# A change to a kernel

A Trainium2 kernel in raw Bass. Each change is traced through the code before it is run; then its result is given, and at the end why.

## The inputs

From the reference program:

~~~python
kernel_name = 'mk_conv_preact_d4_conv_nchw256_r4_36ddb8'
~~~

The reference program's inputs, by name, type and shape:

~~~text
x: float32 [32, 64, 56, 56]
L0_conv_W1: float32 [64, 64, 3, 3]
L0_conv_b1: float32 [64]
L0_conv_g1: float32 [64]
L0_conv_bb1: float32 [64]
L0_conv_W2: float32 [64, 64, 3, 3]
L0_conv_b2: float32 [64]
L0_conv_g2: float32 [64]
L0_conv_bb2: float32 [64]
L1_conv_bn1_g: float32 [64]
L1_conv_bn1_b: float32 [64]
L1_conv_bn1_m: float32 [64]
L1_conv_bn1_v: float32 [64]
L1_conv_conv1_w: float32 [64, 64, 3, 3]
L1_conv_bn2_g: float32 [64]
L1_conv_bn2_b: float32 [64]
L1_conv_bn2_m: float32 [64]
L1_conv_bn2_v: float32 [64]
L1_conv_conv2_w: float32 [64, 64, 3, 3]
L1_conv_threshold: float32 [1]
L2_conv_w1: float32 [32, 32, 3, 3]
L2_conv_w2: float32 [32, 32, 3, 3]
L2_conv_g1: float32 [32]
L2_conv_b1: float32 [32]
L2_conv_g2: float32 [64]
L2_conv_b2: float32 [64]
L2_conv_g3: float32 [32]
L2_conv_b3: float32 [32]
L3_conv_offset_w: float32 [18, 64, 3, 3]
L3_conv_deform_w: float32 [64, 64, 3, 3]
~~~

## The kernel

This version passes the check below. Parts that the changes do not touch are left out, as marked.

~~~python
from contextlib import ExitStack
import numpy as np
import concourse.bass as bass
from concourse import mybir
F32 = mybir.dt.float32
BF16 = mybir.dt.bfloat16
U32 = mybir.dt.uint32
ALU = mybir.AluOpType
ACT = mybir.ActivationFunctionType
AX_X = mybir.AxisListType.X
B, C, H, W = 32, 64, 56, 56
P = 128
# ... lines 13 to 19 left out
TAPS = 9
# ... lines 21 to 33 left out
SLOTS = 7
GROUPS = PX_TILES // SLOTS
# ... lines 36 to 40 left out
def need(eng, sem, value):
    if not (isinstance(value, int) and value <= 0):
        eng.wait_ge(sem, value)
def pause(eng, sem, value, passed):
    if not (isinstance(value, int) and value <= 0):
        eng.wait_ge(sem, value)
        eng.sem_inc(passed, 1)
class Chain:
    def __init__(self, eng, sem, turn, steps):
        self.eng, self.sem, self.base, self.n, self.steps = eng, sem, turn * steps, 0, steps
    def then(self, ins):
        ins.then_inc(self.sem, 1)
        self.n += 1
        self.eng.wait_ge(self.sem, self.base + self.n)
# ... lines 55 to 68 left out
def make_parts(dve, sem, turn, factor, whole, rest, middle, parts, ready):
    c = Chain(dve, sem, turn, 5)
# ... lines 71 to 77 left out
def make_quad_parts(dve, sem, turn, factor, whole, high, rest, middle, masks, parts, ready):
    c = Chain(dve, sem, turn, 4)
# ... lines 80 to 131 left out
class Scope:
# ... lines 133 to 142 left out
    def sem(self, name):
        self.sems.append(self.nc.alloc_semaphore(self.prefix + name))
        return self.sems[-1]
def setup_phase(nc, io, k):
    with ExitStack() as stack:
# ... lines 148 to 160 left out
        loaded, q_zeroed = s.sem("loaded"), s.sem("q_zeroed")
        v_step, a_step, pe_step = s.sem("v_step"), s.sem("a_step"), s.sem("pe_step")
# ... lines 163 to 278 left out
def l0_conv_phase(nc, k, first):
# ... lines 280 to 283 left out
    with ExitStack() as stack:
# ... lines 285 to 305 left out
        x_in, zeroed, x_stat, g_sum, g_ready, sd_ready = (
            s.sem(n) for n in ("x_in", "zeroed", "x_stat", "g_sum", "g_ready", "sd_ready"))
        tile_ready, sq_ready, sq2_ready, sums_a, gn_step = (
            s.sem(n) for n in ("tile_ready", "sq_ready", "sq2_ready", "sums_a", "gn_step"))
        fa_v, fa_a, factor_a, spread_a, v_written = (
            s.sem(n) for n in ("fa_v", "fa_a", "factor_a", "spread_a", "v_written"))
        conv_done, u_ready, sums_b, fb_v, fb_a, factor_b, spread_b, out_ready, stats, stored = (
            s.sem(n) for n in ("conv_done", "u_ready", "sums_b", "fb_v", "fb_a", "factor_b", "spread_b",
                               "out_ready", "stats", "stored"))
        end_v, end_a, end_pe, last_factor = (s.sem(n) for n in ("end_v", "end_a", "end_pe", "last_factor"))
        blank, filled, passed = (s.sem(n) for n in ("blank", "filled", "passed"))
        parts_a_step, parts_b_step = s.sem("parts_a_step"), s.sem("parts_b_step")
# ... lines 318 to 674 left out
def mixed_phase(nc, k):
    with ExitStack() as stack:
# ... lines 677 to 698 left out
        (v2_in, x_in, g0_ready, wt_ready, sqw, xn_ready, sqx, crossed, a_sums, a2_v, a2_a, ab_ready,
# ... lines 700 to 703 left out
         covs, l_stored, end_v, end_a, end_pe) = (
            s.sem(n) for n in (
# ... lines 706 to 712 left out
        parts_w_step, parts_y_step, parts_last_factor, w_parts = (
            s.sem(n) for n in ("parts_w_step", "parts_y_step", "parts_last_factor", "w_parts"))
# ... lines 715 to 725 left out
        with nc.Block() as block:
# ... lines 727 to 966 left out
            def _(dve):
                def stats(st, mv, sem, i):
                    pause(dve, sem, 2 * i + 1, passed)
                    dve.bn_aggr(mv[:, :], st[:, :]).then_inc(sem, 1)
# ... lines 971 to 1162 left out
def sign_conv_phase(nc, k):
    with ExitStack() as stack:
# ... lines 1165 to 1174 left out
        x2_in, l_in, z_ready, x3_stored = ([s.sem(f"{n}{b}") for b in range(2)]
                                           for n in ("x2_in", "l_in", "z_ready", "x3_stored"))
        bordered, co_step, signed, x3_ready, conv, uc_ready, l2_ready, l2_stored, stats = (
            s.sem(n) for n in ("bordered", "co_step", "signed", "x3_ready", "conv", "uc_ready", "l2_ready",
                               "l2_stored", "stats"))
        end_v, end_a, end_pe = s.sem("end_v"), s.sem("end_a"), s.sem("end_pe")
# ... lines 1181 to 1283 left out
                def normalise(m, b):
                    dve.wait_ge(z_ready[b], m + 1)
                    dve.wait_ge(l_in[b], m * 16 + 16)
                    need(dve, x3_stored[b], m * (8 * 16))
                    need(dve, signed, m * 2)
                    dve.scalar_tensor_tensor(x3[b][:, :], lt[b][:, :], k.bn3[:, 1:2], zt[b][:, :],
                                             ALU.mult, ALU.add).then_inc(x3_ready, 1)
                def statistics(m, b, j):
                    return dve.bn_stats(k.stats[:, bass.ds(m * (12 * N) + (b * 6 * N + 6 * j), 6)], l2[:, half_chunk(j)])
                def leaky(chunks):
                    def part(m, b):
                        for j in chunks:
                            n = b * N + j
                            dve.wait_ge(uc_ready, m * (2 * N) + (n + 1))
                            if j == 0:
                                need(dve, l2_stored, m * (2 * 4 * 16) + b * 4 * 16)
                            dve.scalar_tensor_tensor(l2[:, half_chunk(j)], uc[:, n % 2, :], 0.01, uc[:, n % 2, :],
                                                     ALU.mult, ALU.max).then_inc(l2_ready, 1)
                            if j:
                                dve.wait_ge(l2_ready, m * (2 * N) + n)
                                statistics(m, b, j - 1)
                        if j == N - 1:
                            dve.wait_ge(l2_ready, m * (2 * N) + (b + 1) * N)
                            statistics(m, b, j).then_inc(stats, 1)
                    return part
                pipeline(dve, ((coefficients, 1), (leaky((0,)), 0), (normalise, 1), (leaky(range(1, N)), 0)))
                dve.wait_ge(stats, PAIRS)
                c = Chain(dve, end_v, 0, 10)
                c.then(dve.bn_aggr(st[:, 0:2], k.stats[:, :]))
                c.then(dve.tensor_tensor(st[:, 2:3], st[:, 0:1], st[:, 0:1], ALU.mult))
                dve.wait_ge(end_pe, 1)
                c.then(dve.tensor_copy(gm[:, 0:3], ps[:, SMALL, 0:3]))
                c.then(dve.tensor_tensor(gm[:, 3:4], gm[:, 1:2], gm[:, 2:3], ALU.add))
                c.then(dve.tensor_tensor(st[:, 3:4], gm[:, 0:1], gm[:, 0:1], ALU.mult))
                c.then(dve.tensor_tensor(gm[:, 4:5], gm[:, 3:4], st[:, 3:4], ALU.subtract))
                dve.wait_ge(end_a, 1)
                c.then(dve.reciprocal(gm[:, 6:7], gm[:, 5:6]))
                c.then(dve.tensor_tensor(k.bn4[:, 0:1], k.prm[:, 19:20], gm[:, 6:7], ALU.mult))
                c.then(dve.tensor_tensor(gm[:, 7:8], gm[:, 0:1], k.bn4[:, 0:1], ALU.mult))
                c.then(dve.tensor_tensor(k.bn4[:, 1:2], k.prm[:, 20:21], gm[:, 7:8], ALU.subtract))
                c.end()
def deform_phase(nc, io, k):
    K3 = PX_TILES * TAPS
    GK = SLOTS * TAPS
    N = NCH
    FIRST, REST = range(4), range(4, N)
    OFF_ROWS = 32 + 2 * TAPS
    STEPS = 16
    with ExitStack() as stack:
        s = Scope(nc, stack, "e_")
        g = s.sb("g", [P, SLOTS, TAPS * CORNERS])
        index_slots = s.sb("index_slots", [P, SLOTS, TAPS], U32)
        index_next, index_now = s.sb("index_next", [P, K3], U32), s.sb("index_now", [P, K3 + GK], U32)
        w_next, w_now = s.sb("w_next", [P, K3 * 4]), s.sb("w_now", [P, K3 * 4])
        corners = s.sb("corners", [P, TAPS, P])
        x3t, tmp = s.sb("x3t", [P, HW]), s.sb("tmp", [P, HW])
        pad = s.sb("pad", [P, PADDED])
        big = s.sb("big", [C, 2 * HW])
        rt = s.sb("rt", [W, 2 * (H + 3) * C])
        base, index_base = s.sb("base", [P, 2 * K3]), s.sb("index_base", [P, K3])
        table_half = s.sb("table_half", [P, 1])
        w_off, w_def = s.sb("w_off", [P, TAPS * C]), s.sb("w_def", [P, TAPS * C])
        st, mv, gm = s.sb("st", [P, 6 * N]), s.sb("mv", [P, 2]), s.sb("gm", [P, 8])
        sty, fin = s.sb("sty", [C, 12 * N]), s.sb("fin", [C, 16])
        coord, floor_, frac = (tmp[:, n * 2 * K3:(n + 1) * 2 * K3] for n in range(3))
        flat = tmp[:, 6 * K3:7 * K3]
        ps = s.ps("ps", [P, 8, 512])
        TURN, OUT, PREP, HALF, WEIGHTS = (0, 1, 2), 3, (4, 5), 6, 7
        SMALL = PREP[1]
        BATCHES = ((0, 4), (4, 8), (8, TAPS))
        padv = pad[:, :].rearrange("p (y x) -> p y x", x=PW)
        (const_in, cleared, x2_in, l4_in, s_in, x3_step, x3_stored, st_s, mm_s, gn_s, sd_s, pad_ready) = (
            s.sem(n) for n in ("const_in", "cleared", "x2_in", "l4_in", "s_in", "x3_step", "x3_stored",
                               "st_s", "mm_s", "gn_s", "sd_s", "pad_ready"))
        (rows_turned, rt_ready, off_conv, off_ready, off_turned, step, index_ready) = (
            s.sem(n) for n in ("rows_turned", "rt_ready", "off_conv", "off_ready", "off_turned",
                               "coord_step", "index_ready"))
        (weighted, added, passed, bank_done, corners_ready, out_done, out_ready) = (
            s.sem(n) for n in ("weighted", "added", "passed", "bank_done", "corners_ready", "out_done", "out_ready"))
        (final_v, final_a, x3_used, switched, table_stored, w_loaded) = (
# ... lines 1364 to 1370 stand in the diff
            for stage in stages:
                stage(0)
            with eng.Fori(0, PAIRS - 1) as p:
                begin(p)
                for n, stage in enumerate(stages):
                    with eng.Fori(n, n + 1) as group:
                        turn(p, group)
                    stage(p + 1)
                with eng.Fori(len(stages), GROUPS) as group:
                    turn(p, group)
                finish(p)
            begin(PAIRS - 1)
            with eng.Fori(0, GROUPS - 1) as group:
                turn(PAIRS - 1, group)
            turn(PAIRS - 1, GROUPS - 1, last=True)
            finish(PAIRS - 1)
        with nc.Block() as block:
            @block.sync
            def _(sp):
                for dst, name in ((base, "c_base"), (index_base, "c_index"), (w_off, "w3_off"), (w_def, "w3_def")):
                    sp.dma_start(dst[:, :], io[name]).then_inc(const_in, 16)
                def prepare(n):
                    row = n * P if isinstance(n, int) else sp.snap(n * P)
                    img = n * 2 if isinstance(n, int) else sp.snap(n * 2)
                    if not isinstance(n, int):
                        pause(sp, step, n * STEPS, passed)
                        pause(sp, x3_stored, n * 16, passed)
                        pause(sp, pad_ready, n, passed)
                        pause(sp, x3_used, (n - 1) * 2, passed)
                    sp.dma_start(x3t[:, :], k.x2[bass.ds(row, P), :]).then_inc(x2_in, 16)
                    for b in range(2):
                        sp.dma_start(tmp[b * C:b * C + 32, :].rearrange("c (q n) -> c q n", q=2),
                                     k.l2[bass.ds(img + b, 1), :, :, :].rearrange("a q c n -> (a c) q n")
                                     ).then_inc(l4_in, 16)
                    row = n * P if isinstance(n, int) else sp.snap(n * P)
                    sp.wait_ge(x3_step, n * 5 + 4)
                    sp.dma_start(tmp[:, :], k.x3s_rows[bass.ds(row, P), :]).then_inc(s_in, 16)
                    sp.wait_ge(x3_step, n * 5 + 5)
                    sp.dma_start(k.x3[bass.ds(row, P), :], x3t[:, :]).then_inc(x3_stored, 16)
                    img = n * 2 % TABLE_IMAGES if isinstance(n, int) else sp.snap((n % 2) * 2)
                    sp.wait_ge(rt_ready, n * (H // 4) + H // 4)
                    for b in range(2):
                        src = bass.AP(tensor=rt, offset=b * (H + 3) * C,
                                      ap=[[2 * (H + 3) * C, W], [C, TY], [1, ENTRY]])
                        dst = k.table[bass.ds(img + b, 1), :, 1:W + 1, :].rearrange("a y x c -> x (a y) c")
                        sp.dma_start(dst, src).then_inc(table_stored, 16)
                def finish(p, last=False):
                    row = p * P if isinstance(p, int) else sp.snap(p * P)
                    pause(sp, step, PAIRS * STEPS if last else p * STEPS + 2 * STEPS, passed)
                    pause(sp, x3_stored, 16 * PAIRS if last else p * 16 + 32, passed)
                    pause(sp, pad_ready, PAIRS if last else p + 2, passed)
                    if last:
                        sp.wait_ge(x3_used, 2 * p)
                    for b, dst in enumerate((x3t, tmp)):
                        sp.dma_start(dst[0:C, :], k.x3[bass.ds(row + b * C, C), :]).then_inc(x3_back[b], 16)
                    row = p * P if isinstance(p, int) else sp.snap(p * P)
                    for b in range(2):
                        sp.wait_ge(x3_used, p * 2 + (b + 1))
                        sp.dma_start(io["out"][bass.ds(row + b * C, C), :],
                                     big[:, b * HW:(b + 1) * HW]).then_inc(stored[b], 16)
                prepare(0)
                with sp.Fori(0, PAIRS - 1) as p:
                    prepare(p + 1)
                    finish(p)
                finish(PAIRS - 1, last=True)
                for b in range(2):
                    sp.wait_ge(stored[b], 16 * PAIRS)
            @block.gpsimd
            def _(pool):
                pool.memset(pad[:, :], 0.0).then_inc(cleared, 1)
                pool.memset(rt[:, :], 0.0).then_inc(cleared, 1)
                table = k.table.rearrange("b y x c -> (b y x c)").rearrange("(n c) -> n c", c=CORNERS)
                def gather(slot):
                    for tap in range(TAPS):
# ... lines 1445 to 1457 stand in the diff
            def _(act):
                def normalise(n):
                    act.wait_ge(gn_s, n * 4 + 2)
                    act.activation(gm[:, 5:6], gm[:, 4:5], ACT.Sqrt, bias=k.eps[:, :]).then_inc(sd_s, 1)
                    act.wait_ge(gn_s, n * 4 + 4)
                    if isinstance(n, int):
                        act.wait_ge(cleared, 2)
                    else:
                        act.wait_ge(off_conv, n * N)
                    act.activation(inner(pad[:, :]), rows_of(x3t[:, :]), ACT.Identity, bias=gm[:, 7:8],
                                   scale=gm[:, 6:7]).then_inc(pad_ready, 1)
                def columns(n):
                    if not isinstance(n, int):
                        act.wait_ge(table_stored, n * 32)
                    by_row = rt[:, :].rearrange("p (i y c) -> p y i c", i=2, c=C)
                    for q in range(H // 4):
                        act.wait_ge(rows_turned, n * (H // 4) + (q + 1))
                        act.activation(by_row[:, 1 + 4 * q:5 + 4 * q, :, :],
                                       ps[0:W, PREP[q % 2], :].rearrange("p (y i c) -> p y i c", y=4, i=2),
                                       ACT.Copy).then_inc(rt_ready, 1)
                def offsets(n, chunks):
                    if chunks[0] == 0:
                        act.wait_ge(x3_stored, n * 16 + 16)
                    for j in chunks:
                        act.wait_ge(off_conv, n * N + (j + 1))
                        act.activation(x3t[0:OFF_ROWS, chunk(j)], ps[0:OFF_ROWS, PREP[j % 2], 0:CH],
                                       ACT.Copy).then_inc(off_ready, 1)
                def begin(p):
                    for b in range(2):
                        need(act, stored[b], p * 16)
                    act.wait_ge(switched, p * 3 + 2)
                def turn(p, group, last=False):
                    r = p * GROUPS + group
                    act.wait_ge(weighted, r * (SLOTS * 6))
                    act.activation(ps[:, WEIGHTS, 0:SLOTS * TAPS * 4],
                                   at(w_now, group * (SLOTS * TAPS * 4), SLOTS * TAPS * 4),
                                   ACT.Copy).then_inc(w_loaded, 1)
                    for slot in range(SLOTS):
                        t = p * PX_TILES + group * SLOTS + slot
                        for bank in range(3):
                            taps = range(4 * bank, min(4 * bank + 4, TAPS))
                            act.wait_ge(bank_done, t * 3 + (bank + 1))
                            if bank == 0:
                                act.wait_ge(out_done, t)
                            act.activation(corners[:, taps[0]:taps[-1] + 1, :],
                                           ps[:, TURN[bank], 0:len(taps) * P].rearrange("p (k x) -> p k x", x=P),
                                           ACT.Copy).then_inc(corners_ready, 1)
                        act.wait_ge(out_done, t + 1)
                        start = group * (SLOTS * P) + slot * P
                        act.activation(at(big, start, P), ps[0:C, OUT, 0:P], ACT.Copy).then_inc(out_ready, 1)
                def finish(p):
                    act.wait_ge(final_v, p * 3 + 2)
                    act.activation(fin[:, 4:6], fin[:, 1:4:2], ACT.Sqrt, scale=HW / (HW - 1.0)).then_inc(final_a, 1)
                    act.wait_ge(final_v, p * 3 + 3)
                    act.activation(fin[:, 8:10], fin[:, 6:8], ACT.Sigmoid).then_inc(final_a, 1)
                around(act, (normalise, columns, lambda n: offsets(n, FIRST), lambda n: offsets(n, REST),
                             lambda n: None), turn, begin, finish)
            @block.tensor
            def _(pe):
                w_o = w_off[:, :].rearrange("p (t o) -> p t o", t=TAPS)
                w_d = w_def[:, :].rearrange("p (t o) -> p t o", t=TAPS)
                pe.wait_ge(const_in, 4 * 16)
                def means(n):
                    pe.wait_ge(st_s, n * 2 + 2)
                    pe.matmul(ps[:, SMALL, 0:2], k.pg[:, :], mv[:, :], start=True, stop=True)
                    pe.matmul(ps[:, SMALL, 2:3], k.pd[:, :], mv[:, 0:1], start=True, stop=True).then_inc(mm_s, 1)
                def columns(n):
                    pe.wait_ge(pad_ready, n + 1)
                    need(pe, step, n * STEPS)
                    for q in range(H // 4):
                        if q >= 2:
                            pe.wait_ge(rt_ready, n * (H // 4) + (q - 1))
                        for y in range(4):
                            mm = pe.matmul(ps[0:W, PREP[q % 2], y * P:(y + 1) * P],
                                           padv[:, 1 + 4 * q + y, 1:W + 1], k.ident[:, :], start=True, stop=True)
                        mm.then_inc(rows_turned, 1)
                def offsets(n, chunks):
                    for j in chunks:
                        if j < 2:
                            pe.wait_ge(rt_ready, n * (H // 4) + H // 4)
# ... lines 1538 to 1543 left out
                def turn_offsets(n):
                    pe.wait_ge(off_ready, n * N + N)
                    for t in range(PX_TILES):
                        half, col = divmod(t, 25)
                        runs = [(b, max(t * P - b * HW, 0), min((t + 1) * P - b * HW, HW)) for b in range(2)]
                        for b, lo, hi in runs:
                            if lo < hi:
                                rows = slice(32 * b, 32 * b + 2 * TAPS)
                                to = b * HW + lo - t * P
                                mm = pe.matmul(ps[to:to + hi - lo, PREP[half], col * 2 * TAPS:(col + 1) * 2 * TAPS],
                                               x3t[rows, lo:hi], k.ident[rows, rows], start=True, stop=True)
                        if t in (24, PX_TILES - 1):
                            mm.then_inc(off_turned, 1)
                def turn(p, group, last=False):
                    for slot in range(SLOTS):
                        t = p * PX_TILES + group * SLOTS + slot
                        pe.wait_ge(corners_ready, t * 3)
                        for tap in range(TAPS):
                            if tap % 4 == 0:
                                pe.wait_ge(added, t * 3 + (tap // 4 + 1))
                            mm = pe.transpose(ps[:, TURN[tap // 4], (tap % 4) * P:(tap % 4 + 1) * P],
                                              g[:, slot, tap * CORNERS:tap * CORNERS + 2 * C], k.ident[:, :])
# ... lines 1566 to 1573 left out
                                           start=(tap == 0), stop=(tap == TAPS - 1))
                        mm.then_inc(out_done, 1)
                none = lambda p: None
                around(pe, (means, columns, lambda n: offsets(n, FIRST), lambda n: offsets(n, REST), turn_offsets),
                       turn, none, none)
            @block.vector
            def _(dve):
                by_tap = lambda buffer, width: buffer.rearrange("p (n w) -> p n w", w=width)
                dve.memset(table_half[:, :], 0.0).then_inc(half_ready, 1)
                dve.wait_ge(half_ready, 1)
                dve.wait_ge(const_in, 4 * 16)
                def normalise(n):
                    dve.wait_ge(x2_in, n * 16 + 16)
                    dve.wait_ge(l4_in, n * 32 + 32)
                    for b in range(2):
                        part = slice(b * C, b * C + 32)
                        for odd in range(2):
                            x3 = x3t[part, :].rearrange("p (y q x) -> p q y x", q=2, x=W)[:, odd]
                            l2 = tmp[part, :].rearrange("p (q y x) -> p q y x", q=2, x=W)[:, odd]
                            dve.scalar_tensor_tensor(x3, l2, k.bn4[part, 0:1], x3, ALU.mult,
                                                     ALU.add).then_inc(x3_step, 1)
                    dve.wait_ge(x3_step, n * 5 + 4)
                    dve.wait_ge(s_in, n * 16 + 16)
                    dve.scalar_tensor_tensor(x3t[:, :], tmp[:, :], k.bn4[:, 1:2], x3t[:, :],
                                             ALU.add, ALU.add).then_inc(x3_step, 1)
                    dve.wait_ge(x3_step, n * 5 + 5)
                    for j in range(N):
                        ins = dve.bn_stats(st[:, 6 * j:6 * j + 6], x3t[:, chunk(j)])
                    ins.then_inc(st_s, 1)
                    pause(dve, st_s, n * 2 + 1, passed)
                    dve.bn_aggr(mv[:, :], st[:, :]).then_inc(st_s, 1)
                    c = Chain(dve, gn_s, n, 4)
                    dve.wait_ge(mm_s, n + 1)
                    c.then(dve.tensor_copy(gm[:, 0:3], ps[:, SMALL, 0:3]))
                    c.then(dve.scalar_tensor_tensor(gm[:, 4:5], gm[:, 2:3], gm[:, 2:3], gm[:, 1:2], ALU.mult, ALU.add))
                    dve.wait_ge(sd_s, n + 1)
                    c.then(dve.reciprocal(gm[:, 6:7], gm[:, 5:6]))
                    dve.scalar_tensor_tensor(gm[:, 7:8], gm[:, 0:1], -1.0, gm[:, 6:7], ALU.mult,
                                             ALU.mult).then_inc(gn_s, 1)
                def positions(n):
                    c = Chain(dve, step, n, STEPS)
                    for half, (lo, hi) in enumerate(((0, 25), (25, PX_TILES))):
                        cols = slice(lo * 2 * TAPS, hi * 2 * TAPS)
                        dve.wait_ge(off_turned, n * 2 + (half + 1))
                        c.then(dve.tensor_tensor(coord[:, cols], ps[:, PREP[half], 0:(hi - lo) * 2 * TAPS],
                                                 base[:, cols], ALU.add))
                    c.then(dve.tensor_scalar(coord, coord, -1.0, float(H), ALU.max, ALU.min))
                    c.then(dve.tensor_scalar(floor_, coord, MAGIC, MAGIC, ALU.add, ALU.subtract))
                    c.then(dve.tensor_tensor(frac, floor_, coord, ALU.is_gt))
                    c.then(dve.tensor_tensor(floor_, floor_, frac, ALU.subtract))
                    c.then(dve.tensor_tensor(frac, coord, floor_, ALU.subtract))
                    c.then(dve.tensor_scalar(coord, frac, -1.0, 1.0, ALU.mult, ALU.add))
                    y0, x0 = by_tap(floor_, 2)[:, :, 0], by_tap(floor_, 2)[:, :, 1]
                    c.then(dve.scalar_tensor_tensor(flat, y0, float(TX), x0, ALU.mult, ALU.add))
                    c.then(dve.tensor_scalar(flat, flat, float(ENTRY), table_half[:, 0:1], ALU.mult, ALU.add))
                    c.then(dve.tensor_tensor(index_next[:, :], flat, index_base[:, :], ALU.add))
                    c.then(dve.tensor_scalar(table_half[:, :], table_half[:, :], -1.0,
                                             float(2 * IMAGE_ENTRIES * ENTRY), ALU.mult, ALU.add))
                    w4 = by_tap(w_next[:, :], 4)
                    for side, xs in enumerate((coord, frac)):
                        for lower, ys in enumerate((coord, frac)):
                            c.then(dve.tensor_tensor(w4[:, :, 2 * side + lower], by_tap(xs, 2)[:, :, 1],
                                                     by_tap(ys, 2)[:, :, 0], ALU.mult))
                    c.end()
                    pause(dve, table_stored, n * 32 + 32, passed)
                    if isinstance(n, int):
                        switch(0)
                        for slot in range(SLOTS):
                            issue(slot, slot * TAPS)
                    else:
                        dve.tensor_copy(index_now[:, K3:K3 + GK], index_next[:, 0:GK]).then_inc(switched, 1)
                        pause(dve, switched, n * 3, passed)
                def issue(slot, start):
                    dve.tensor_copy(index_slots[:, slot, :], at(index_now, start, TAPS)).then_inc(index_ready, 1)
                def switch(turn):
                    dve.tensor_copy(index_now[:, 0:K3], index_next[:, :]).then_inc(switched, 1)
                    dve.tensor_copy(w_now[:, :], w_next[:, :]).then_inc(switched, 1)
                    dve.wait_ge(switched, turn * 3 + 2)
                def turn(p, group, last=False):
                    r = p * GROUPS + group
# ... lines 1654 to 1666 stand in the diff
                            need(dve, added, t * 3 + n)
                            dve.tensor_tensor(half, sides[:, lo:hi, 1, :, :], spread(1), ALU.mult).then_inc(weighted, 1)
                            dve.tensor_tensor(left, left, spread(0), ALU.mult).then_inc(weighted, 1)
                            dve.wait_ge(weighted, t * 6 + (2 * n + 2))
                            dve.tensor_tensor(left, left, half, ALU.add).then_inc(added, 1)
                def finish(p):
                    dve.wait_ge(out_ready, p * PX_TILES + PX_TILES)
                    for j in range(2 * N):
                        ins = dve.bn_stats(sty[:, 6 * j:6 * j + 6], big[:, j * CH:(j + 1) * CH])
                    ins.then_inc(final_v, 1)
                    pause(dve, final_v, p * 3 + 1, passed)
                    c = Chain(dve, final_v, p, 3)
                    c.n = 1
                    dve.bn_aggr(fin[:, 0:2], sty[:, 0:6 * N])
                    c.then(dve.bn_aggr(fin[:, 2:4], sty[:, 6 * N:12 * N]))
                    dve.wait_ge(final_a, p * 2 + 1)
                    c.then(dve.tensor_tensor(fin[:, 6:8], fin[:, 0:4:2], fin[:, 4:6], ALU.add))
                    dve.wait_ge(final_a, p * 2 + 2)
                    for b, x3 in enumerate((x3t, tmp)):
                        dve.wait_ge(x3_back[b], p * 16 + 16)
                        part = big[:, b * HW:(b + 1) * HW]
                        dve.scalar_tensor_tensor(part, part, fin[:, 8 + b:9 + b], x3[0:C, :],
                                                 ALU.mult, ALU.add).then_inc(x3_used, 1)
                    c.end()
                    if not isinstance(p, int):
                        switch(p + 1)
                none = lambda p: None
                around(dve, (normalise, none, none, none, positions), turn, none, finish)
def build(nc, io):
    with ExitStack() as outer, ExitStack() as early:
        k = Kept()
        s = Scope(nc, outer, "k_")
        for name in ("x", "v1", "v2", "x2", "l1", "x3"):
            if name != "x":
                io[name] = nc.dram_tensor(f"{name}_dram", [B * C, HW], F32).ap()
        k.x, k.v1, k.v2, k.x2, k.l1, k.x3 = (io[n] for n in ("x", "v1", "v2", "x2", "l1", "x3"))
        x3s = nc.dram_tensor("x3s_dram", [B * C, HW], F32).ap()
        k.x3s_rows = x3s
        k.x3s = x3s.rearrange("(b i j) n -> b i j n", i=16, j=4)
        k.l2 = nc.dram_tensor("l2_dram", [B, 2, 32, HW // 2], F32).ap()
        k.table = nc.dram_tensor("table_dram", [TABLE_IMAGES, TY, TX, ENTRY], F32).ap()
        k.sel, k.bsel = s.sb("sel", [P, NS * SUMS]), s.sb("bsel", [PART_ROWS, NS * P], BF16)
        k.quad_sel, k.quad_ones = s.sb("quad_sel", [P, ROUNDS * 32]), s.sb("quad_ones", [P, SLICES * P], BF16)
        k.masks = s.sb("masks", [P, 2])
        k.pg, k.pd, k.pa, k.pda, k.p4, k.ident, k.ones_block = (
            s.sb(n, [P, P]) for n in ("pg", "pd", "pa", "pda", "p4", "ident", "ones_block"))
        k.prm = s.sb("prm", [P, len(PARAMS)])
        k.q_bn = s.sb("q_bn", [P, 4])
        k.eps, k.one = s.sb("eps", [P, 1]), s.sb("one", [P, 1])
        k.bn1, k.bn2, k.bn4 = (s.sb(n, [P, 2]) for n in ("bn1", "bn2", "bn4"))
        k.bn3 = s.sb("bn3", [P, 3])
        k.gn0, k.gn2 = s.sb("gn0", [P, 2 * PAIRS]), s.sb("gn2", [P, 2 * PAIRS])
        k.stats = s.sb("stats", [P, 6 * NCH * PAIRS])
        e = Scope(nc, early, "w_")
        k.q1, k.q2 = e.sb("q1", [P, TAPS * P], BF16), e.sb("q2", [P, TAPS * P], BF16)
        k.s1, k.s2 = ([e.sb(f"s{m}_{n}", [P, taps * P], BF16) for n in range(3)]
                      for m, taps in ((1, TAPS), (2, PAIR_TAPS)))
        with ExitStack() as first:
            f = Scope(nc, first, "w_")
            k.w01, k.w02 = f.sb("w01", [P, TAPS * C]), f.sb("w02", [P, TAPS * C])
            setup_phase(nc, io, k)
            l0_conv_phase(nc, k, True)
            l0_conv_phase(nc, k, False)
        mixed_phase(nc, k)
        sign_conv_phase(nc, k)
        early.close()
        deform_phase(nc, io, k)
def raw_channel(j):
    return (j % 2) * 32 + j // 2
def layouts(inputs):
    a = {name: np.asarray(v) for name, v in inputs.items()}
    out = {"x": a["x"].reshape(B * C, HW)}
    def twice(w):
        full = np.zeros((2, C, TAPS, 2, C), np.float32)
        for b in range(2):
            full[b, :, :, b, :] = w
        return full.reshape(P, TAPS * P)
    def both_rows(w):
        full = np.zeros((2, C, 4, 3, 2, 2, 32), np.float32)
        for b in range(2):
# ... lines 1747 to 1813 left out
    group = same & (c[:, None] // 2 == c[None, :] // 2)
    channel = c[:, None] == c[None, :]
    eye = np.eye(P, dtype=np.float32)
    out["c_pg"] = np.where(group, 0.5, 0.0).astype(np.float32)
    out["c_pd"] = np.where(group, eye - 0.5, 0.0).astype(np.float32)
# ... lines 1819 to 1828 left out
    tap = np.arange(TAPS)[None, None, :]
# ... lines 1830 to 1848 left out
~~~

## The check

Each version is built for the chip and then run in the instruction-level simulator with its race detector on. The run must end, and the outputs must be finite and agree with the reference within bounds. A version can fail by a data race, a semaphore race, a deadlock, NaN or inf, wrong values, a read of memory that it has not written, or a refusal by the build. The simulator fills memory that was never written with NaN and refuses most reads of bytes that still belong to an earlier tile.

## Change 1, to the kernel above

~~~diff
--- before.py
+++ after.py
@@ -1364,7 +1364,7 @@
             s.sem(n) for n in ("final_v", "final_a", "x3_used", "switched", "table_stored", "w_loaded"))
         half_ready = s.sem("half_ready")
         x3_back, stored = ([s.sem(f"{n}{b}") for b in range(2)] for n in ("x3_back", "stored"))
-        gathered = [s.sem(f"gathered{n}") for n in range(SLOTS)]
+        gathered, last_gathered = ([s.sem(f"{name}{n}") for n in range(SLOTS)] for name in ("gathered", "last_gathered"))
         def at(buffer, start, width):
             return buffer[:, start:start + width] if isinstance(start, int) else buffer[:, bass.ds(start, width)]
         def around(eng, stages, turn, begin, finish):
@@ -1445,13 +1445,16 @@
                         pool.indirect_dma_start(
                             out=g[:, slot, tap * CORNERS:(tap + 1) * CORNERS], out_offset=None, in_=table,
                             in_offset=bass.IndirectOffsetOnAxis(ap=index_slots[:, slot, tap:tap + 1], axis=1),
-                        ).then_inc(gathered[slot], 16)
+                        ).then_inc((gathered if tap < TAPS - 1 else last_gathered)[slot], 16)
                 for slot in range(SLOTS):
                     pool.wait_ge(index_ready, slot + 1)
+                    if slot:
+                        pool.wait_ge(gathered[slot - 1], 16 * (TAPS - 1))
                     gather(slot)
                 with pool.Fori(1, PAIRS * GROUPS) as r:
                     for slot in range(SLOTS):
                         pool.wait_ge(bank_done, (r - 1) * (3 * SLOTS) + (3 * slot + 3))
+                        pool.wait_ge(gathered[(slot - 1) % SLOTS], r * (16 * (TAPS - 1)) + (16 * (TAPS - 1) if slot else 0))
                         pause(pool, index_ready, r * SLOTS + (slot + 1), passed)
                         gather(slot)
             @block.scalar
@@ -1654,13 +1657,15 @@
                     dve.wait_ge(w_loaded, r + 1)
                     for slot in range(SLOTS):
                         t = r * SLOTS + slot
-                        dve.wait_ge(gathered[slot], r * (16 * TAPS) + 16 * TAPS)
-                        if not last:
-                            issue(slot, group * GK + (GK + slot * TAPS))
+                        dve.wait_ge(gathered[slot], r * (16 * (TAPS - 1)) + 16 * (TAPS - 1))
                         sides = g[:, slot, :].rearrange("p (k s n c) -> p k s n c", s=2, n=2, c=C)
                         w4 = ps[:, WEIGHTS, slot * TAPS * 4:(slot + 1) * TAPS * 4].rearrange(
                             "p (k s n) -> p k s n", s=2, n=2)
                         for n, (lo, hi) in enumerate(BATCHES):
+                            if hi == TAPS:
+                                dve.wait_ge(last_gathered[slot], r * 16 + 16)
+                                if not last:
+                                    issue(slot, group * GK + (GK + slot * TAPS))
                             left = sides[:, lo:hi, 0, :, :]
                             half = ps[:, HALF, 0:(hi - lo) * 2 * C].rearrange("p (k n c) -> p k n c", n=2, c=C)
                             spread = lambda side: w4[:, lo:hi, side, :].unsqueeze(3).broadcast_to([P, hi - lo, 2, C])
~~~

### Trace

1. Hunks in order.
 (a) `gathered` becomes two lists of seven semaphores, `gathered` and `last_gathered`.
 (b) `gather(slot)` increments `gathered[slot]` for taps 0..7 and `last_gathered[slot]` for tap 8.
 (c) The Pool queue gains a wait on the previous slot's `gathered`, in the first round and in the loop.
 (d) The DVE `turn` waits for 128 per round on `gathered[slot]`. The wait on `last_gathered[slot]` and the `issue` call move into the third batch. Buffers concerned: `g`, `index_slots`, `index_now`. No shape, PSUM bank or SBUF size changes.

2. Names and counts. The expression `([s.sem(f"{name}{n}") for n in range(SLOTS)] for name in ("gathered", "last_gathered"))` yields two lists and unpacks into two names. The semaphore names are gathered0..6 and last_gathered0..6, all distinct. This phase's semaphores are 12 + 7 + 7 + 6 + 1 + 4 + 7 = 44 before and 51 after. The Trainium skill's big-picture page gives 256 per core. How the scope releases earlier phases' semaphores is left out, but seven more is a small addition.

3. The geometry. H·W = 3136 and a pair of images gives 6272 pixels, so 49 tiles of 128. With SLOTS = 7 there are 7 groups per pair, and 32 images make 16 pairs, so 112 rounds. TAPS = 9, so 8 gathers go to `gathered[slot]` per round, 8·16 = 128, and one to `last_gathered[slot]`, 16. At the end `gathered[slot]` is 112·128 = 14336, below the old 16128.

4. Can the DVE wait pass too early? The DMA page warns that several DMAs in flight on one semaphore make intermediate values meaningless. Round 0: the wait is 128, and only eight gathers, each adding 16, can have incremented that semaphore, so 128 means all eight. Could round 1's gathers contribute? They follow `pause(pool, index_ready, r * SLOTS + (slot + 1), passed)`, which for r = 1, slot 0 wants 8. `positions(0)` supplies 7 and the eighth comes from DVE's `issue(0, ...)` in round 0, which is after both DVE waits for slot 0. A middle round, r = 50: the wait is 6400 + 128 = 6528, and round 51's gather for that slot needs `issue` of round 50. The total is met only by full sets. For `last_gathered`, round r wants 16r + 16 and only one DMA per round adds to it, so the same gate holds.

5. Is tap 8's data read before it lands? `BATCHES = ((0, 4), (4, 8), (8, TAPS))`. The first two batches touch `sides[:, 0:4]` and `sides[:, 4:8]`, both left and right halves, that is columns tap·CORNERS for taps 0..7 only. Gather tap 8 writes `g[:, slot, 8*CORNERS:9*CORNERS]`, disjoint bytes. The third batch has hi = 9 = TAPS, so `dve.wait_ge(last_gathered[slot], r * 16 + 16)` stands before its multiplies. On the PE, the transpose of tap 8 is preceded by `pe.wait_ge(added, t * 3 + (tap // 4 + 1))` = t·3 + 3, the third add, while taps 0..3 and 4..7 need the first and second adds. Each is incremented after DVE saw the respective gathers, so PE inherits the order.

6. Does `issue` overwrite `index_slots[:, slot, :]` while a gather still reads it? Taps 0..7 read columns 0..7 and tap 8 reads column 8. The `tensor_copy` writes all nine. In DVE order it follows the wait for `gathered[slot]` at 128r + 128 and the wait for `last_gathered[slot]` at 16r + 16. All nine DMAs have completed, so the write-after-read is covered. Had `issue` stayed at its former place, tap 8 would have been exposed; it moved with the new wait.

7. Does the later `issue` read stale or changed `index_now`? In group 3 slot 2 it reads start 3·63 + 63 + 18, inside the current table. In group 6 it reads K3 + slot·9, the tail written by `positions` with `pause(dve, switched, n * 3, passed)` behind it. `positions(p+1)` runs after group 4, so groups 5 and 6 come after it. The `switch(p + 1)` that rewrites columns 0..K3 sits in `finish`, behind `dve.wait_ge(out_ready, p * PX_TILES + PX_TILES)`. That depends on the last slot's third add, itself later on DVE than the moved `issue`. No read moves past a write.

8. g reuse. Round r's gather into slot s follows `bank_done` at (r−1)·21 + 3s + 3. That value comes from the PE after the third transpose bank of that slot, for round r = 1 and slot 0 the value 3. The lines that increment `bank_done` are among those left out; the diff does not touch them. PE waited on the third `added` first, so DVE's reads and in-place writes of that slot are finished too. This includes tap 8's columns.

9. The new Pool waits, by hand. Round 0: slot 0 has none; slot 1 waits `gathered[0]` ≥ 128, whose eight gathers were issued just above; slot 6 waits `gathered[5]` ≥ 128. Round 1, slot 0: `(0 - 1) % 7` = 6 and the threshold 1·128 + 0 = 128, the sum of round 0 for slot 6. Slot 1: `gathered[0]` ≥ 256, reached by round 1's gather of slot 0 issued immediately before. Last round r = 111: slot 0 wants `gathered[6]` ≥ 14208 = 111·128, and slot 6 wants `gathered[5]` ≥ 14336. Every threshold is met by DMAs already issued, so none depends on a later Pool instruction.

10. A cycle through DVE? DVE at slot s, round r, needs the nine gathers of that slot. Pool needs `index_ready` r·7 + s + 1, from DVE round r−1, and `bank_done` of round r−1. `issue` of round r−1 now precedes the third batch, while `bank_done` needs that third batch, so the move adds no dependency Pool did not already have. In the final turn `last=True` skips `issue`; the total is 7 + 111·7 = 784, and Pool's last want is 111·7 + 7 = 784.

11. Table rewriting in DRAM. `prepare(p+1)` rewrites the half used by pair p−1 after `sp.wait_ge(x3_step, n * 5 + 5)`. That step is DVE work after all turns of p−1, each of which waited for both semaphores. Tap 8's reads are therefore included.

12. Neighbouring waits and operand rules. With `issue` moved, `need(dve, added, ...)` follows the `gathered` wait directly, which the old last turn already had in the same form. No new operand form appears. `last_gathered` is awaited in every round, the final one included, so no DMA is left unobserved at the block's end.

13. Weighing. No fault survives. The riskiest new access is DVE's third batch and its `issue` against the in-flight tap 8 gather. Both are closed by `dve.wait_ge(last_gathered[slot], r * 16 + 16)`, with `gathered[slot]` already at the full round's count. The forecast is that the version passes.

Verdict before the run: it passes the check (chance of passing: 93 in 100).

### Result

The version passed the check. It also gave the right result on a Trainium2 chip.

## Why change 1 passed

A near version failed with a semaphore race:

~~~text
SemaphoreRace: Pool (I-10997) waits for semaphore $137 e_gathered0 >= 128, which can be met by Pool (I-10969) (incremented it to 16), Pool (I-10972) (incremented it to 32), Pool (I-10975) (incremented it to 48), Pool (I-10978) (incremented it to 64), Pool (I-10981) (incremented it to 80), Pool (I-10984) (incremented it to 96), Pool (I-10987) (incremented it to 112), Pool (I-10990) (incremented it to 128) and also by Pool (I-10972) (incremented it to 32), Pool (I-10975) (incremented it to 48), Pool (I-10978) (incremented it to 64), Pool (I-10981) (incremented it to 80), Pool (I-10984) (incremented it to 96), Pool (I-10987) (incremented it to 112), Pool (I-10990) (incremented it to 128), Pool  [cut]
~~~

From that version to this one:

~~~diff
--- before.py
+++ after.py
@@ -1365,5 +1365,5 @@
         half_ready = s.sem("half_ready")
         x3_back, stored = ([s.sem(f"{n}{b}") for b in range(2)] for n in ("x3_back", "stored"))
-        gathered = [s.sem(f"gathered{n}") for n in range(SLOTS)]
+        gathered, last_gathered = ([s.sem(f"{name}{n}") for n in range(SLOTS)] for name in ("gathered", "last_gathered"))
         def at(buffer, start, width):
             return buffer[:, start:start + width] if isinstance(start, int) else buffer[:, bass.ds(start, width)]
@@ -1446,5 +1446,5 @@
                             out=g[:, slot, tap * CORNERS:(tap + 1) * CORNERS], out_offset=None, in_=table,
                             in_offset=bass.IndirectOffsetOnAxis(ap=index_slots[:, slot, tap:tap + 1], axis=1),
-                        ).then_inc(gathered[slot], 16)
+                        ).then_inc((gathered if tap < TAPS - 1 else last_gathered)[slot], 16)
                 for slot in range(SLOTS):
                     pool.wait_ge(index_ready, slot + 1)
@@ -1455,5 +1455,5 @@
                     for slot in range(SLOTS):
                         pool.wait_ge(bank_done, (r - 1) * (3 * SLOTS) + (3 * slot + 3))
-                        pool.wait_ge(gathered[(slot - 1) % SLOTS], (r if slot else r - 1) * (16 * TAPS) + 16 * (TAPS - 1))
+                        pool.wait_ge(gathered[(slot - 1) % SLOTS], r * (16 * (TAPS - 1)) + (16 * (TAPS - 1) if slot else 0))
                         pause(pool, index_ready, r * SLOTS + (slot + 1), passed)
                         gather(slot)
@@ -1658,11 +1658,13 @@
                     for slot in range(SLOTS):
                         t = r * SLOTS + slot
-                        dve.wait_ge(gathered[slot], r * (16 * TAPS) + 16 * TAPS)
-                        if not last:
-                            issue(slot, group * GK + (GK + slot * TAPS))
+                        dve.wait_ge(gathered[slot], r * (16 * (TAPS - 1)) + 16 * (TAPS - 1))
                         sides = g[:, slot, :].rearrange("p (k s n c) -> p k s n c", s=2, n=2, c=C)
                         w4 = ps[:, WEIGHTS, slot * TAPS * 4:(slot + 1) * TAPS * 4].rearrange(
                             "p (k s n) -> p k s n", s=2, n=2)
                         for n, (lo, hi) in enumerate(BATCHES):
+                            if hi == TAPS:
+                                dve.wait_ge(last_gathered[slot], r * 16 + 16)
+                                if not last:
+                                    issue(slot, group * GK + (GK + slot * TAPS))
                             left = sides[:, lo:hi, 0, :, :]
                             half = ps[:, HALF, 0:(hi - lo) * 2 * C].rearrange("p (k n c) -> p k n c", n=2, c=C)
~~~

The easiest break was Pool's new wait, `pool.wait_ge(gathered[slot - 1], 16 * (TAPS - 1))`, for 128. In the near version all nine gathers of a slot did `.then_inc(gathered[slot], 16)`, so the semaphore went on to 144 and 128 was a part count. Its message says just this: Pool (I-10997) waits for `e_gathered0 >= 128`, which the increments from I-10969 to I-10990 can meet, and also a set that starts at I-10972 and goes on to another Pool instruction. That one is likely the ninth gather; the text is cut there. The rule is in the message, and the DMA page agrees: DMAs in flight finish in no fixed order, so a part count does not name its contributors.

Here `(gathered if tap < TAPS - 1 else last_gathered)[slot]` leaves eight increments a round on `gathered[slot]`. When Pool waits for 128 in round 0, or later for `r * (16 * (TAPS - 1))`, with 128 more where `slot` is not 0, every increment issued so far on that semaphore is needed. Round r+1 cannot add early: its gathers stand behind `pause(pool, index_ready, ...)`, fed by an `issue` that follows both DVE waits. Tap 8 is guarded by `dve.wait_ge(last_gathered[slot], r * 16 + 16)`, placed before the third batch reads it and before `issue` rewrites its index column. The chip run was also right.

The trace in hindsight. The forecast was right. Step 4 decided it: only eight gathers can have raised `gathered[slot]` when 128 is reached, and later rounds are gated by `index_ready`. Step 9 adds the Pool thresholds, 128, 256, 14208 and 14336, each the full sum issued so far; it argues there about progress and leaves the ambiguity of a part count to step 4. Steps 5 and 6 close tap 8 and the index overwrite. Step 8 rested on the left-out `bank_done` increments, and step 2 on left-out scope code for releasing semaphores; the pass in the simulator shows neither stopped the checked run.

To carry over. When a wait is added on a semaphore that several in-flight DMAs raise, check that its value equals the sum of every increment that is ordered neither after the wait nor after the increments it counts; a part count that leaves such an increment out can be repaired by putting the remaining DMAs on their own semaphore, with a wait before their data is read or their index buffer rewritten.
